# A change to a kernel

A Trainium2 kernel in raw Bass. Each change is traced through the code before it is run; then its result is given, and at the end why.

## The inputs

From the reference program:

~~~python
kernel_name = 'mk_prb_d2_jaxref_r8_9d6a14'
~~~

The reference program's inputs, by name, type and shape:

~~~text
L0_attn_x: float32 [32, 256, 128]
L0_attn_rby: float32 [3]
L0_attn_Wq: float32 [128, 128]
L0_attn_bq: float32 [128]
L0_attn_Wk: float32 [128, 128]
L0_attn_bk: float32 [128]
L0_attn_Wv: float32 [128, 128]
L0_attn_bv: float32 [128]
L0_attn_Wo: float32 [128, 128]
L0_attn_bo: float32 [128]
L0_attn_ln_gamma: float32 [128]
L0_attn_ln_beta: float32 [128]
L0_ffn_Wg: float32 [128, 8]
L0_ffn_W1: float32 [8, 128, 256]
L0_ffn_W2: float32 [8, 256, 128]
L1_attn_qkv_w: float32 [384, 128]
L1_attn_qkv_b: float32 [384]
L1_attn_proj_w: float32 [128, 128]
L1_attn_proj_b: float32 [128]
L1_attn_projection_matrix: float32 [64, 8]
L1_ffn_router_W: float32 [2, 128, 6]
L1_ffn_router_b: float32 [2, 6]
L1_ffn_gate_bias: float32 [2, 6]
L1_ffn_exp_Wup: float32 [6, 128, 128]
L1_ffn_exp_bup: float32 [6, 128]
L1_ffn_exp_Wg: float32 [6, 128, 128]
L1_ffn_exp_bg: float32 [6, 128]
L1_ffn_exp_Wdown: float32 [6, 128, 128]
L1_ffn_exp_bdown: float32 [6, 128]
L1_ffn_share_Wup: float32 [128, 256]
L1_ffn_share_bup: float32 [256]
L1_ffn_share_Wg: float32 [128, 128]
L1_ffn_share_bg: float32 [128]
L1_ffn_share_Wdown: float32 [128, 128]
L1_ffn_share_bdown: float32 [128]
L1_ffn_norm_w: float32 [2, 128]
~~~

## The kernel

This version passes the check below. Parts that the changes do not touch are left out, as marked.

~~~python
import math
from contextlib import ExitStack
import concourse.bass as bass
from concourse import mybir
F32 = mybir.dt.float32
F32R = mybir.dt.float32r
I32 = mybir.dt.int32
ALU = mybir.AluOpType
ACT = mybir.ActivationFunctionType
AX = mybir.AxisListType
P = 128
SEQ = 256
# ... lines 13 to 21 left out
BASE = 32
# ... lines 23 to 199 left out
def choice_block(nc, core):
    with ExitStack() as ctx:
# ... lines 202 to 221 left out
        ps = ctx.enter_context(nc.psum_tensor("c_ps", [P, 512], F32))
# ... lines 223 to 255 left out
                own.link(dve.tensor_tensor(cand_i[:, :], best_i[:, :], bit_i[:, :], ALU.bitwise_or))
                dve.tensor_scalar(junk[:, :], pt[:, :], cand_i[:, :].bitcast(F32), 0.0, ALU.is_ge, ALU.add,
                                  accum_out=count[:, :]).then_inc(counted, 1)
                dve.wait_ge(summed, i + 1 + BASE)
                own.link(dve.tensor_scalar(hit_i[:, :], ps_n[:, 0:1], float(CAP), bit_f[:, 0:1], ALU.is_ge, ALU.mult))
                own.step(dve.tensor_tensor(best_i[:, :], best_i[:, :], hit_i[:, :], ALU.bitwise_or))
                own.step(dve.tensor_scalar(bit_i[:, :], bit_i[:, :], 1, None, ALU.logical_shift_right))
                own.step(dve.tensor_scalar(bit_f[:, :], bit_f[:, :], 0.5, None, ALU.mult))
                dve.wait_ge(bits_own, i * 5 + 5 + BASE)
            dve.tensor_scalar(junk[:, :], pt[:, :], best_i[:, :].bitcast(F32), 0.0, ALU.is_gt, ALU.add,
                              accum_out=count[:, :]).then_inc(counted1, 1)
            dve.wait_ge(summed1, 1 + BASE)
            c.link(dve.tensor_scalar(left[:, :], ps_n[:, 0:1], -1.0, float(CAP), ALU.mult, ALU.add))
            c.link(dve.tensor_scalar(key[:, :], pt[:, :], best_i[:, :].bitcast(F32), None, ALU.is_equal))
            c.link(dve.tensor_tensor(key[:, :], key[:, :], field(core, "rev_index"), ALU.mult))
            c.link(dve.memset(bit_f[:, :], float(1 << (INDEX_BITS - 1))))
            with dve.Fori(0, INDEX_BITS) as i:
                own = Chain(dve, ties_own, i * 4)
                own.link(dve.tensor_tensor(cand_f[:, :], best_f[:, :], bit_f[:, :], ALU.add))
                dve.tensor_scalar(junk[:, :], key[:, :], cand_f[:, :], 0.0, ALU.is_ge, ALU.add,
                                  accum_out=count[:, :]).then_inc(counted2, 1)
                dve.wait_ge(summed2, i + 1 + BASE)
                own.link(dve.tensor_scalar(hit_f[:, :], ps_n[:, 0:1], left[:, 0:1], bit_f[:, 0:1], ALU.is_ge, ALU.mult))
                own.step(dve.tensor_tensor(best_f[:, :], best_f[:, :], hit_f[:, :], ALU.add))
                own.step(dve.tensor_scalar(bit_f[:, :], bit_f[:, :], 0.5, None, ALU.mult))
                dve.wait_ge(ties_own, i * 4 + 4 + BASE)
            c.link(dve.tensor_scalar(key[:, :], key[:, :], best_f[:, :], None, ALU.is_ge))
            c.link(dve.tensor_scalar(junk[:, :], pt[:, :], best_i[:, :].bitcast(F32), None, ALU.is_gt))
            dve.tensor_tensor(junk[:, :], junk[:, :], key[:, :], ALU.add).then_inc(chosen, 1)
            dve.wait_ge(back, 1 + BASE)
            c.link(dve.tensor_copy(flat(sel), ps[:, :]))
            c.link(dve.tensor_tensor(a[:, :, :], probs[:, :, :], sel[:, :, :], ALU.mult))
            c.link(dve.scalar_tensor_tensor(flat(a), flat(sel), -1.0, flat(a), ALU.add, ALU.add))
            c.link(dve.tensor_reduce(row[:, :], a[:, :, :], AX.X, ALU.max))
            c.link(dve.tensor_scalar(row[:, :], row[:, :], 0.0, -4.0, ALU.is_ge, ALU.mult))
            c.link(dve.tensor_tensor(work[:, :, :], probs[:, :, :], over(row), ALU.add))
            c.link(dve.tensor_tensor(a[:, :, :], a[:, :, :], work[:, :, :], ALU.max))
            c.link(dve.tensor_reduce(row[:, :], a[:, :, :], AX.X, ALU.max))
            c.link(dve.tensor_tensor(work[:, :, :], a[:, :, :], over(row), ALU.is_equal))
            c.link(dve.tensor_tensor(work[:, :, :], work[:, :, :],
                                     field(core, "rev_expert").unsqueeze(1).broadcast_to([P, TILES, E0]), ALU.mult))
            c.link(dve.tensor_reduce(row2[:, :], work[:, :, :], AX.X, ALU.max))
            c.link(dve.tensor_tensor(work[:, :, :], work[:, :, :], over(row2), ALU.is_equal))
            c.link(dve.tensor_tensor(core.gates[:, :, :], work[:, :, :], over(row), ALU.mult))
        @block.scalar
        def _(act):
            act.wait_ge(shifted, 1 + BASE)
            act.activation(work[:, :, :], work[:, :, :], ACT.Exp).then_inc(exped, 1)
        @block.tensor
        def _(pe):
            same = field(core, "same_expert")
            pe.wait_ge(probs_ready, 1 + BASE)
            for q in range(4):
                last = pe.transpose(ps[:, q * P:(q + 1) * P],
                                    probs[:, 16 * q:16 * q + 16, :].rearrange("p t e -> p (t e)"), ident)
            last.then_inc(turned, 1)
            with pe.Fori(0, VALUE_BITS) as i:
                pe.wait_ge(counted, i + 1 + BASE)
                pe.matmul(ps_n[:, 0:1], same, count[:, :], start=True, stop=True).then_inc(summed, 1)
            pe.wait_ge(counted1, 1 + BASE)
            pe.matmul(ps_n[:, 0:1], same, count[:, :], start=True, stop=True).then_inc(summed1, 1)
            with pe.Fori(0, INDEX_BITS) as i:
                pe.wait_ge(counted2, i + 1 + BASE)
                pe.matmul(ps_n[:, 0:1], same, count[:, :], start=True, stop=True).then_inc(summed2, 1)
            pe.wait_ge(chosen, 1 + BASE)
            for q in range(4):
                last = pe.transpose(ps[:, q * P:(q + 1) * P], junk[:, q * P:(q + 1) * P], ident)
            last.then_inc(back, 1)
class Batch:
    def __init__(self, n, par):
        self.n, self.par = n, par
def over_periods(eng, slot):
    def period(b, at=lambda n: Batch(n, n % 2), steady=False):
        four = [at(b + d) if steady or 0 <= b + d < BATCH else None for d in (-1, 0, 1, 2)]
        for u in range(8):
            slot(u, *four)
    for b in (-2, -1, 0):
        period(b)
    with eng.Fori(0, (BATCH - 4) // 2) as i:
        for par in (1, 0):
# ... lines 336 to 345 stand in the diff
    with ExitStack() as ctx:
        sb = lambda name, shape, dt=F32: ctx.enter_context(nc.sbuf_tensor(name, shape, dt))
        sem = lambda name: based(nc, ctx, name)
        pb = lambda name, cols: ctx.enter_context(nc.psum_tensor(name, [P, cols], F32))
        G = HEADS // 4
        pe_t = sb("a_pe_t", [P, SEQ])
        pe_bo = sb("a_pe_bo", [P, 2, P])
        ang = sb("a_ang", [P, SEQ])
        turns = sb("a_turns", [P, SEQ])
        small = sb("a_small", [P, 16])
        bq = sb("a_bq", [P, 4])
        bk = sb("a_bk", [P, 4])
        gamma = sb("a_gamma", [P, P])
        wo = sb("a_wo", [P, P])
        xpt = sb("a_xpt", [P, 2, SEQ])
        full = sb("a_full", [P, 2, SEQ])
        upper = sb("a_upper", [P, 2, SEQ], F32R)
        qs = sb("a_qs", [P, 2, G, SEQ], F32R)
        qm = sb("a_qm", [P, G, SEQ], F32R)
        ks = sb("a_ks", [P, G, SEQ], F32R)
        kz = sb("a_kz", [P, 2, G, 4, SEQ], F32R)
        vs = sb("a_vs", [P, 2, 2, HEADS, 32])
        mx = sb("a_mx", [P, 2, 2, HEADS])
        mx_hi = sb("a_mx_hi", [P, 2, HEADS], F32R)
        mrow = sb("a_mrow", [P, 2, HEADS, 32])
        ex = sb("a_ex", [P, 2, 4, SEQ])
        ot = sb("a_ot", [P, G, SEQ])
        rec = sb("a_rec", [P, 2, HEADS])
        at = sb("a_at", [P, 2, HEADS, HD])
        att = sb("a_att", [P, 2, P])
        xpb = sb("a_xpb", [P, 2, P])
        y = sb("a_y", [P, 2, P])
        st = sb("a_st", [P, 2, 6])
        mv = sb("a_mv", [P, 2, 2])
        ve = sb("a_ve", [P, 2])
        rstd = sb("a_rstd", [P, 2])
        z = sb("a_z", [P, 2, P])
        ps_a = [pb(f"a_ps_a{u}", 512) for u in range(2)]
        ps_s = [pb(f"a_ps_s{u}", 1024) for u in range(2)]
        ps_o = [pb(f"a_ps_o{u}", 512) for u in range(2)]
        setup, pe_ready, pe_turned, pe_bo_ready = sem("a_setup"), sem("a_pe_ready"), sem("a_pe_turned"), sem("a_pe_bo_ready")
        split, kz_in = sem("a_split"), [sem(f"a_kz_in{u}") for u in range(2)]
        reduced, dve_set, zeroed = sem("a_reduced"), sem("a_dve_set"), sem("a_zeroed")
        xpt_ready, projected, full_ready = sem("a_xpt_ready"), sem("a_projected"), sem("a_full_ready")
        upper_ready = sem("a_upper_ready")
        v_made, v_ready = sem("a_v_made"), sem("a_v_ready")
        rows_made, max_done = sem("a_rows_made"), sem("a_max_done")
        mx_own, mrow_ready = sem("a_mx_own"), sem("a_mrow_ready")
        m_turned, qm_ready = sem("a_m_turned"), sem("a_qm_ready")
        scored, exped, av_done = sem("a_scored"), sem("a_exped"), sem("a_av_done")
        ot_ready = sem("a_ot_ready")
        o_turned, rec_ready, at_ready = sem("a_o_turned"), sem("a_rec_ready"), sem("a_at_ready")
        at_turned, att_ready, out_made = sem("a_at_turned"), sem("a_att_ready"), sem("a_out_made")
        xn_own, xpb_ready, y_ready = sem("a_xn_own"), sem("a_xpb_ready"), sem("a_y_ready")
        st_ready, mv_ready = sem("a_st_ready"), sem("a_mv_ready")
        ve_ready, rstd_ready, z_ready, z_own, stored = (sem("a_ve_ready"), sem("a_rstd_ready"), sem("a_z_ready"),
                                                        sem("a_z_own"), sem("a_stored"))
        nc.all_engine_barrier()
        block = ctx.enter_context(nc.Block())
        ident = field(core, "ident")
        rby = field(core, "rby")
        red, blue, yellow = rby[:, 0:1], rby[:, 1:2], rby[:, 2:3]
        factor, eps, tmp = small[:, 0:1], small[:, 1:2], small[:, 2:3]
        TENSION = 0.0
        SIN_QUARTER = 0.1
        SIN_HALF = 0.1 * math.sin(2.0 * math.pi * 0.5)
        @block.gpsimd
        def _(pool):
            c = Chain(pool, setup)
            c.link(pool.memset(small[:, 8:9], -0.5))
            c.link(pool.tensor_scalar(small[:, 3:4], red, TENSION * HD, float(HD), ALU.mult, ALU.add))
            c.link(pool.tensor_tensor(small[:, 4:5], small[:, 3:4], small[:, 8:9], ALU.pow))
            c.link(pool.tensor_scalar(small[:, 5:6], red, 0.1, 1.0, ALU.mult, ALU.add))
            c.link(pool.tensor_scalar(small[:, 6:7], blue, 0.05, None, ALU.mult))
            c.link(pool.tensor_tensor(small[:, 5:6], small[:, 5:6], small[:, 6:7], ALU.add))
            c.link(pool.tensor_scalar(small[:, 6:7], yellow, 0.15, None, ALU.mult))
            c.link(pool.tensor_tensor(small[:, 5:6], small[:, 5:6], small[:, 6:7], ALU.add))
            c.link(pool.tensor_tensor(factor, small[:, 5:6], small[:, 4:5], ALU.mult))
            c.link(pool.tensor_scalar(bq[:, :], field(core, "bq"), factor, None, ALU.mult))
            c.link(pool.tensor_scalar(bk[:, :], field(core, "bk"), field(core, "ones_k"), None, ALU.add))
# ... lines 426 to 444 left out
            def upper_half(p, s):
                pool.wait_ge(full_ready, 8 * p.n + s + 1 + BASE)
# ... lines 447 to 474 left out
            def slot(u, t, b, r, p):
# ... lines 476 to 486 left out
            over_periods(pool, slot)
# ... lines 488 to 503 left out
                sp.wait_ge(kz_in[pair], 64 * BATCH + BASE)
        @block.vector
        def _(dve):
            c = Chain(dve, reduced)
            c.link(dve.tensor_scalar(small[:, 9:10], yellow, SIN_QUARTER, 1.0, ALU.mult, ALU.add))
            c.link(dve.reciprocal(small[:, 10:11], small[:, 9:10]))
            c.link(dve.tensor_scalar(small[:, 11:12], field(core, "inv_base"), small[:, 10:11], None, ALU.mult))
            c.link(dve.tensor_scalar(ang[:, :], field(core, "positions"), small[:, 11:12], field(core, "phase"), ALU.mult, ALU.add))
            c.link(dve.tensor_scalar(turns[:, :], ang[:, :], 1.0 / (2.0 * math.pi), 12582912.0, ALU.mult, ALU.add))
            c.link(dve.tensor_scalar(turns[:, :], turns[:, :], -12582912.0, None, ALU.add))
            c.link(dve.scalar_tensor_tensor(ang[:, :], turns[:, :], -6.28125, ang[:, :], ALU.mult, ALU.add))
            c.link(dve.scalar_tensor_tensor(ang[:, :], turns[:, :], 6.28125 - 2.0 * math.pi, ang[:, :], ALU.mult, ALU.add))
            c.link(dve.tensor_scalar(ang[:, :], ang[:, :], 3.1415925, -3.1415925, ALU.min, ALU.max))
            c.link(dve.memset(kz[:, :, :, :, :].bitcast(F32), 0.0))
            dve.wait_ge(pe_turned, 1 + BASE)
            dve.tensor_tensor(pe_bo[:, :, :], ps_a[0][:, 0:SEQ].rearrange("p (t d) -> p t d", t=2),
                              field(core, "bo").unsqueeze(1).broadcast_to([P, 2, P]), ALU.add).then_inc(dve_set, 1)
            dve.wait_ge(zeroed, 3 + BASE)
            def halve(p, s):
                g, isk = s % 4, s < 4
                dve.wait_ge(upper_ready, 8 * p.n + s + 1 + BASE)
                if s in (0, 2):
                    dve.wait_ge(kz_in[s // 2], 64 * p.n + BASE)
                out = ks[:, g] if isk else qs[:, p.par, g]
                dve.scalar_tensor_tensor(out, upper[:, s % 2].bitcast(F32), field(core, "lo_k" if isk else "lo_q"),
                                         full[:, s % 2], ALU.mult, ALU.add).then_inc(split, 1)
            def values(r, t, place):
                dve.wait_ge(v_made, 2 * r.n + t + 1 + BASE)
                dve.wait_ge(av_done, 8 * r.n - 8 + BASE)
                dve.tensor_tensor(vs[:, r.par, t, :, 0:HD], ps_a[place % 2][:, 0:P].rearrange("p (h d) -> p h d", d=HD),
                                  field(core, "bv").rearrange("p (h d) -> p h d", d=HD), ALU.add).then_inc(v_ready, 1)
            def maxima(r, s, place):
                g, t, jp = s // 4, s // 2 % 2, s % 2
                dve.wait_ge(rows_made, 16 * r.n + s + 1 + BASE)
                dve.tensor_reduce(mx[:, r.par, t, 4 * g + 2 * jp:4 * g + 2 * jp + 2],
                                  ps_a[place % 2][:, :].rearrange("p (h k) -> p h k", h=2), AX.X, ALU.max).then_inc(max_done, 1)
            def max_rows(r):
                dve.wait_ge(max_done, 16 * r.n + 16 + BASE)
                dve.tensor_scalar(mx_hi[:, :, :], mx[:, r.par], -1.0, None, ALU.mult).then_inc(mx_own, 1)
                dve.wait_ge(mx_own, r.n + 1 + BASE)
                dve.wait_ge(m_turned, 2 * r.n + BASE)
                dve.tensor_copy(mrow[:, :, :, 24], mx_hi[:, :, :].bitcast(F32)).then_inc(mrow_ready, 1)
                dve.scalar_tensor_tensor(mrow[:, :, :, 25], mx[:, r.par], -1.0, mx_hi[:, :, :].bitcast(F32),
                                         ALU.mult, ALU.subtract).then_inc(mrow_ready, 1)
            def fold(b, half):
                dve.wait_ge(m_turned, 2 * b.n + half + 1 + BASE)
                dve.wait_ge(scored, 8 * b.n - 4 + 4 * half + BASE)
                dve.tensor_tensor(qm[:, 2 * half:2 * half + 2, :], ps_o[0][:, :].rearrange("p (g q) -> p g q", g=2),
                                  qs[:, b.par, 2 * half:2 * half + 2, :].bitcast(F32), ALU.add).then_inc(qm_ready, 1)
            def norm(b, t):
                ps = ps_o[1][:, :].rearrange("p (h r) -> p h r", r=32)
                dve.wait_ge(o_turned, 2 * b.n + t + 1 + BASE)
                dve.reciprocal(rec[:, t, :], ps[:, :, HD]).then_inc(rec_ready, 1)
                dve.wait_ge(rec_ready, 2 * b.n + t + 1 + BASE)
                dve.wait_ge(at_turned, b.n + BASE)
                dve.tensor_tensor(at[:, t], ps[:, :, 0:HD], rec[:, t, :].unsqueeze(2).broadcast_to([P, HEADS, HD]),
                                  ALU.mult).then_inc(at_ready, 1)
            def sum_y(b):
                dve.wait_ge(xpb_ready, b.n + 1 + BASE)
                dve.wait_ge(out_made, b.n + 1 + BASE)
                dve.tensor_tensor(y[:, :, :], ps_o[1][:, 256:512].rearrange("p (t d) -> p t d", t=2), xpb[:, :, :],
                                  ALU.add).then_inc(y_ready, 1)
                dve.wait_ge(y_ready, b.n + 1 + BASE)
                for t in range(2):
                    dve.bn_stats(st[:, t, :], y[:, t]).then_inc(st_ready, 1)
                dve.wait_ge(st_ready, 2 * b.n + 2 + BASE)
                carry_wait(core, dve)
                for t in range(2):
                    dve.bn_aggr(mv[:, t, :], st[:, t, :]).then_inc(mv_ready, 1)
            def make_z(b):
                dve.wait_ge(rstd_ready, b.n + 1 + BASE)
                dve.wait_ge(stored, b.n + BASE)
                for t in range(2):
                    dve.tensor_scalar(z[:, t], y[:, t], mv[:, t, 0:1], rstd[:, t:t + 1],
                                      ALU.subtract, ALU.mult).then_inc(z_ready, 1)
            def slot(u, t, b, r, p):
                if u == 0 and b:
                    fold(b, 1)
                if u == 0 and r:
                    halve(r, 7)
# ... lines 584 to 591 stand in the diff
                    norm(t, u)
                if t and u == 3:
                    sum_y(t)
                if t and u == 5:
                    make_z(t)
                if r and u == 5:
                    max_rows(r)
                if r and u == 7:
                    fold(r, 0)
            over_periods(dve, slot)
        @block.scalar
        def _(act):
            act.wait_ge(reduced, 9 + BASE)
            act.activation(pe_t[:, :], ang[:, :], ACT.Sin).then_inc(pe_ready, 1)
            act.wait_ge(setup, 18 + BASE)
            def biased(p, s, place):
                g, isk = s % 4, s < 4
                act.wait_ge(projected, 8 * p.n + s + 1 + BASE)
                act.wait_ge(split, 8 * p.n + s - 1 + BASE)
                act.activation(full[:, s % 2], ps_a[place % 2][:, 0:SEQ], ACT.Identity,
                               bias=(bk if isk else bq)[:, g:g + 1], scale=1.0 if isk else factor).then_inc(full_ready, 1)
            def exp(b, u):
                act.wait_ge(scored, 8 * b.n + u + 1 + BASE)
                act.wait_ge(av_done, 8 * b.n + u - 1 + BASE)
                act.activation(ex[:, u % 2], ps_s[u % 2][:, :].rearrange("p (j q) -> p j q", j=4), ACT.Exp).then_inc(exped, 1)
            def move_o(b, half):
                act.wait_ge(av_done, 8 * b.n + 4 * half + 4 + BASE)
                act.wait_ge(o_turned, 2 * b.n + BASE)
                act.activation(ot[:, 2 * half:2 * half + 2], ps_o[half][:, :].rearrange("p (g q) -> p g q", g=2),
                               ACT.Copy).then_inc(ot_ready, 1)
            def move_at(t):
                act.wait_ge(at_turned, t.n + 1 + BASE)
                act.activation(att[:, :, :].rearrange("p t d -> p (t d)"), ps_o[1][:, 0:256], ACT.Copy).then_inc(att_ready, 1)
            def slot(u, t, b, r, p):
                if u == 0 and t:
                    move_o(t, 1)
                for kind, s, place in uses(u, r, p)[0]:
                    if kind == "P":
                        biased(p, s, place)
                if b:
                    exp(b, u)
                if u == 2 and t:
                    move_at(t)
                if u == 4 and b:
                    move_o(b, 0)
            over_periods(act, slot)
        @block.tensor
        def _(pe):
            pe.wait_ge(pe_ready, 1 + BASE)
            for t in range(2):
                last = pe.transpose(ps_a[0][:, t * P:(t + 1) * P], pe_t[:, t * P:(t + 1) * P], ident)
            last.then_inc(pe_turned, 1)
            pe.wait_ge(setup, 18 + BASE)
            pe.wait_ge(dve_set, 1 + BASE)
            def bank(r, p, place, order):
                if place >= 2:
                    kind, s = order[place - 2][0], int(order[place - 2][1:])
                    if kind == "P":
# ... lines 650 to 659 stand in the diff
                pe.wait_ge(xpt_ready, p.n + 1 + BASE)
                pe.matmul(ps[:, 0:SEQ], w[:, g * P:(g + 1) * P], xpt[:, p.par], start=True, stop=True).then_inc(projected, 1)
            def values(r, t, ps):
                pe.matmul(ps[:, 0:P], xpt[:, r.par, t * P:(t + 1) * P], field(core, "wv"),
                          start=True, stop=True).then_inc(v_made, 1)
            def rows(r, s, ps):
                g, t, jp = s // 4, s // 2 % 2, s % 2
                if s % 4 == 0:
                    pe.wait_ge(split, 8 * r.n + 5 + g + BASE)
                    pe.wait_ge(kz_in[g // 2], 64 * r.n + 64 + BASE)
                pe.matmul(ps[:, :], qs[:, r.par, g, t * P:(t + 1) * P],
                          kz[:, r.par, g, 2 * jp:2 * jp + 2, :], start=True, stop=True).then_inc(rows_made, 1)
            def turn_max(r, half):
                pe.wait_ge(mrow_ready, 2 * r.n + 2 + BASE)
                if half == 0:
                    pe.wait_ge(ot_ready, 2 * r.n - 1 + BASE)
                else:
                    pe.wait_ge(qm_ready, 2 * r.n + 1 + BASE)
                for g in range(2):
                    for t in range(2):
                        h = 4 * (2 * half + g)
                        last = pe.transpose(ps_o[0][:, (2 * g + t) * P:(2 * g + t + 1) * P],
                                            mrow[:, t, h:h + 4, :].rearrange("p h r -> p (h r)"), ident)
                last.then_inc(m_turned, 1)
            def scores(b, u):
                g, kt = u // 2, u % 2
                pe.wait_ge(qm_ready, 2 * b.n + g // 2 + 1 + BASE)
                pe.wait_ge(exped, 8 * b.n + u - 1 + BASE)
                for j in range(4):
                    last = pe.matmul(ps_s[u % 2][:, j * SEQ:(j + 1) * SEQ], kz[:, b.par, g, j, kt * P:(kt + 1) * P],
                                     qm[:, g, :], start=True, stop=True)
                last.then_inc(scored, 1)
            def weighted(b, u):
                g, kt = u // 2, u % 2
                pe.wait_ge(exped, 8 * b.n + u + 1 + BASE)
                if u == 0:
                    pe.wait_ge(v_ready, 2 * b.n + 2 + BASE)
                    pe.wait_ge(qm_ready, 2 * b.n + 2 + BASE)
                if u == 4:
                    pe.wait_ge(y_ready, b.n + BASE)
                at_g = slice(SEQ * (g % 2), SEQ * (g % 2) + SEQ)
                for j in range(4):
                    last = pe.matmul(ps_o[g // 2][32 * j:32 * j + 32, at_g], vs[:, b.par, kt, 4 * g + j, :],
                                     ex[:, u % 2, j, :], start=kt == 0, stop=kt == 1)
                last.then_inc(av_done, 1)
            def turn_o(b, t):
                pe.wait_ge(ot_ready, 2 * b.n + 2 + BASE)
                if t == 1:
                    pe.wait_ge(at_ready, 2 * b.n + 1 + BASE)
                for g in range(G):
                    last = pe.transpose(ps_o[1][:, g * P:(g + 1) * P], ot[:, g, t * P:(t + 1) * P], ident)
                last.then_inc(o_turned, 1)
            def turn_at(b):
                pe.wait_ge(at_ready, 2 * b.n + 2 + BASE)
                for t in range(2):
                    last = pe.transpose(ps_o[1][:, t * P:(t + 1) * P], at[:, t].rearrange("p h d -> p (h d)"), ident)
                last.then_inc(at_turned, 1)
            def output(b):
                pe.wait_ge(att_ready, b.n + 1 + BASE)
                for t in range(2):
                    last = pe.matmul(ps_o[1][:, 256 + t * P:256 + (t + 1) * P], att[:, t], wo[:, :], start=True, stop=True)
                last.then_inc(out_made, 1)
            def slot(u, t, b, r, p):
                here, order = uses(u, r, p)
                if u == 0 and t:
                    weighted(t, 7)
                if u == 0 and b:
                    turn_max(b, 1)
                for kind, s, place in here:
                    if kind == "P":
                        project(p, s, bank(r, p, place, order))
                if b:
                    scores(b, u)
# ... lines 733 to 740 stand in the diff
                    if u < 2:
                        turn_o(t, u)
                    if u == 2:
                        turn_at(t)
                    if u == 3:
                        output(t)
                if r and u == 6:
                    turn_max(r, 0)
            over_periods(pe, slot)
def expert_block(nc, core):
    with ExitStack() as ctx:
        sb = lambda name, shape, dt=F32: ctx.enter_context(nc.sbuf_tensor(name, shape, dt))
        sem = lambda name: based(nc, ctx, name)
        pb = lambda name, cols: ctx.enter_context(nc.psum_tensor(name, [P, cols], F32))
        N = GROUP * P
        hid = sb("e_hid", [P, 2, 2, N])
        w1_hi = sb("e_w1_hi", [P, E0, 2, P], F32R)
        w1_lo = sb("e_w1_lo", [P, E0, 2, P], F32R)
        x_hi = sb("e_x_hi", [P, 2, N], F32R)
        x_lo = sb("e_x_lo", [P, 2, N], F32R)
        acc = sb("e_acc", [P, 2, GROUP, P])
        gate = sb("e_gate", [P, 2, GROUP, E0])
        ps_h = [pb(f"e_ps_h{u}", 512) for u in range(4)]
        ps_y = [pb(f"e_ps_y{u}", 512) for u in range(2)]
        gate_ready, h_made, h_ready, y_made = sem("e_gate_ready"), sem("e_h_made"), sem("e_h_ready"), sem("e_y_made")
        acc_step, stored = sem("e_acc_step"), sem("e_stored")
        w_hi_ready, w_lo_ready, x_hi_ready, x_lo_ready = (sem("e_w_hi_ready"), sem("e_w_lo_ready"), sem("e_x_hi_ready"),
                                                          sem("e_x_lo_ready"))
        nc.all_engine_barrier()
        block = ctx.enter_context(nc.Block())
        ROUNDS = TILES // GROUP // 2
        w1 = field(core, "w1").rearrange("p (e f n) -> p e f n", e=E0, f=2)
        w2 = field(core, "w2").rearrange("p (e f n) -> p e f n", e=E0, f=2)
        @block.gpsimd
        def _(pool):
            with pool.Fori(0, ROUNDS) as i:
                for u in range(2):
                    n = 2 * i + u
                    group = core.xnt[:, bass.ds(n * N, N)]
                    pool.wait_ge(h_made, 16 * n - 16 + BASE)
                    carry_wait(core, pool)
                    pool.tensor_copy(x_hi[:, u], group).then_inc(x_hi_ready, 1)
                    pool.wait_ge(x_hi_ready, n + 1 + BASE)
                    carry_wait(core, pool)
                    pool.tensor_tensor(x_lo[:, u], group, x_hi[:, u].bitcast(F32), ALU.subtract).then_inc(x_lo_ready, 1)
        @block.tensor
        def _(pe):
            def hidden(n, n_side, e):
                pe.wait_ge(x_lo_ready, n + 1 + BASE)
                for f in range(2):
                    pe.wait_ge(h_ready, (16 * n + 2 * e + f - 3 if e >= 2 else 16 * n) + BASE)
                    product(pe, ps_h[2 * (e % 2) + f][:, :], (w1_hi[:, e, f, :], w1_lo[:, e, f, :]),
                            (x_hi[:, n_side], x_lo[:, n_side])).then_inc(h_made, 1)
            def output(n, e):
                pe.wait_ge(h_ready, 16 * n + 2 * e + 2 + BASE)
                pe.wait_ge(acc_step, (32 * n + 4 * e - 4 if e >= 1 else 32 * n) + BASE)
                for t in range(GROUP):
                    for f in range(2):
                        last = pe.matmul(ps_y[e % 2][:, t * P:(t + 1) * P], hid[:, e % 2, f, t * P:(t + 1) * P],
                                         w2[:, e, f, :], start=f == 0, stop=f == 1)
                last.then_inc(y_made, 1)
            pe.wait_ge(w_lo_ready, E0 + BASE)
            with pe.Fori(0, ROUNDS) as i:
                for u in range(2):
                    n = 2 * i + u
                    for e in range(E0 + 1):
                        if e < E0:
                            hidden(n, u, e)
                        if e >= 1:
                            output(n, e - 1)
        @block.scalar
        def _(act):
            with act.Fori(0, ROUNDS) as i:
                for u in range(2):
                    n = 2 * i + u
                    for e in range(E0):
                        for f in range(2):
                            act.wait_ge(h_made, 16 * n + 2 * e + f + 1 + BASE)
                            act.wait_ge(y_made, (8 * n + e - 1 if e >= 2 else 8 * n) + BASE)
                            act.activation(hid[:, e % 2, f, :], ps_h[2 * (e % 2) + f][:, :], ACT.Gelu).then_inc(h_ready, 1)
# ... lines 821 to 845 left out
def second_block(nc, core, out_dram):
    with ExitStack() as ctx:
# ... lines 848 to 948 left out
        def over_runs(eng, head, slot):
            def window(run, nxt, then):
                for k in range(TAIL, STEPS):
                    slot(k, None, run, nxt)
                for k in range(TAIL):
                    slot(k, run, nxt, then)
            start = Run(0, 0)
            head(start)
            for k in range(TAIL):
                slot(k, None, start, Run(0, 1))
# ... lines 959 to 967 left out
        def _(pool):
# ... lines 969 to 998 left out
            def slot(k, prev, run, nxt):
# ... lines 1000 to 1023 left out
            over_runs(pool, head, slot)
# ... lines 1025 to 1036 left out
        def _(dve):
# ... lines 1038 to 1178 left out
            def slot(k, prev, run, nxt):
# ... lines 1180 to 1207 left out
            over_runs(dve, head, slot)
        @block.scalar
        def _(act):
# ... lines 1211 to 1247 left out
            def slot(k, prev, run, nxt):
# ... lines 1249 to 1273 left out
            over_runs(act, head, slot)
        @block.tensor
        def _(pe):
# ... lines 1277 to 1406 left out
            def slot(k, prev, run, nxt):
# ... lines 1408 to 1453 left out
            over_runs(pe, head, slot)
# ... lines 1455 to 1541 left out
def kernel(**inputs):
# ... lines 1543 to 1551 left out
    x = nc.dram_tensor("x_dram", (TILES * P, P), F32, kind="ExternalInput").ap()
    pack = nc.dram_tensor("pack_dram", (P, PACK + PACK_0), F32, kind="ExternalInput").ap()
    out = nc.dram_tensor("out_dram", (TILES * P, P), F32, kind="ExternalOutput").ap()
# ... lines 1555 to 1557 left out
~~~

## The check

Each version is built for the chip and then run in the instruction-level simulator with its race detector on. The run must end, and the outputs must be finite and agree with the reference within bounds. A version can fail by a data race, a semaphore race, a deadlock, NaN or inf, wrong values, a read of memory that it has not written, or a refusal by the build. The simulator fills memory that was never written with NaN and refuses most reads of bytes that still belong to an earlier tile.

## Change 1, to the kernel above

~~~diff
--- before.py
+++ after.py
@@ -336,10 +336,9 @@
             period(2 - par, lambda n: Batch(2 * i + n, n % 2), steady=True)
     for b in range(BATCH - 3, BATCH + 1):
         period(b)
-USES = [["P0", "R0", "R1", "R2"], ["P1", "R3", "R4", "R5"], ["P2", "V0", "V1", "R6", "R7"], ["P3", "R8", "R9", "R10"],
-        ["P4", "R11", "R12", "R13"], ["P5", "R14", "R15"], ["P6"], ["P7"]]
+USES = [['P0', 'R2', 'R3', 'R4'], ['P1', 'R5', 'R6'], ['P2', 'V0', 'V1', 'R7', 'R8'], ['P3', 'R9', 'R10', 'R11'], ['P4', 'R12', 'R13', 'R14'], ['P5', 'R15'], ['P6', 'N0'], ['P7', 'N1']]
 def uses(u, r, p):
-    here = [[x for x in slot if (p if x[0] == "P" else r)] for slot in USES]
+    here = [[x for x in slot if (p if x[0] in "PN" else r)] for slot in USES]
     start = sum(len(slot) for slot in here[:u])
     return [(x[0], int(x[1:]), start + k) for k, x in enumerate(here[u])], [x for slot in here for x in slot]
 def attention_block(nc, core):
@@ -584,8 +583,8 @@
                 for kind, s, place in uses(u, r, p)[0]:
                     if kind == "V":
                         values(r, s, place)
-                    if kind == "R":
-                        maxima(r, s, place)
+                    if kind in "RN":
+                        maxima(r if kind == "R" else p, s, place)
                 if u >= 1 and p:
                     halve(p, u - 1)
                 if t and u < 2:
@@ -650,10 +649,10 @@
                         pe.wait_ge(full_ready, 8 * p.n + s + 1 + BASE)
                     if kind == "V":
                         pe.wait_ge(v_ready, 2 * r.n + s + 1 + BASE)
-                    if kind == "R":
-                        pe.wait_ge(max_done, 16 * r.n + s + 1 + BASE)
+                    if kind in "RN":
+                        pe.wait_ge(max_done, 16 * (r if kind == "R" else p).n + s + 1 + BASE)
                 elif r:
-                    pe.wait_ge(full_ready, 8 * r.n + 7 + place + BASE)
+                    pe.wait_ge(max_done, 16 * r.n + 3 + place + BASE)
                 return ps_a[place % 2]
             def project(p, s, ps):
                 g, w = s % 4, field(core, "wk" if s < 4 else "wq")
@@ -733,8 +732,8 @@
                 for kind, s, place in here:
                     if kind == "V":
                         values(r, s, bank(r, p, place, order))
-                    if kind == "R":
-                        rows(r, s, bank(r, p, place, order))
+                    if kind in "RN":
+                        rows(r if kind == "R" else p, s, bank(r, p, place, order))
                 if u >= 1 and b:
                     weighted(b, u - 1)
                 if t:
~~~

### Trace

1. The diff, hunk by hunk.
 - `USES`: R0 and R1 leave the list, N0 joins slot 6 and N1 slot 7, and R2 to R15 are spread over slots 0 to 5. This touches the order on `ps_a[0]` and `ps_a[1]`.
 - `uses`: N entries are kept when `p` exists, and places are renumbered.
 - DVE slot: `maxima` takes batch `p` for N. It touches `mx`, `rows_made`, `max_done`.
 - PE `bank`, place >= 2: an N predecessor waits on `max_done` with `p.n`.
 - PE `bank`, place < 2: the wait changes from `full_ready, 8 * r.n + 7 + place` to `max_done, 16 * r.n + 3 + place`.
 - PE slot: `rows` takes batch `p` for N. It touches `qs`, `kz`, `split`, `kz_in`, `rows_made`.

2. Place counts. Full period, old: 4+4+5+4+4+3+1+1 = 26. New: 4+3+5+4+4+2+2+2 = 26. Both are even, and place 0 is bank 0 and place 1 is bank 1 in each period. The first period is b = -2, where `four` is (-3, -2, -1, 0): only p = Batch(0) exists. Its new list is P0, P1, P2, P3, P4, P5, P6, N0, P7, N1: 10 places, even. Parity carries over.

3. Coverage of the 16 maxima. Slots 0 to 5 hold R2-R4, R5-R6, R7-R8, R9-R11, R12-R14, R15: fourteen. With N0 and N1 in the period before, that makes 16. `max_rows(r)` runs in DVE slot 5 after the loop over uses, so after R15, and waits `16 * r.n + 16`. N0 of the next batch comes in slot 6, later on the same queue. The order in which DVE issues the maxima is monotone across batches, and PE issues the rows in the same order. The counts close.

4. Does N0 have its operands in slot 6? `rows(p, 0)` has s % 4 == 0 and waits `split` >= 8n+5. `halve(p, u - 1)` gives halve 4 in DVE slot 5, so the count 8n+5 is reached before DVE slot 6. That covers `ks` group 0 (s = 0) and `qs` group 0 (s = 4). It also waits `kz_in[0]` >= 64n+64. The DMAs that raise it stand in left-out lines. They need halves 0 and 1, from slots 1 and 2. In period -2 no batch b exists whose scores could be awaited; for later periods the printed lines do not give the DMA's own waits. N1 has s = 1, so `rows` itself waits for nothing, but it follows N0 on PE and uses the same g = 0, and those waits are already passed.

5. Does `mx` collide? N writes `mx[:, p.par, ...]`, while `max_rows(r)` reads `mx[:, r.par]`. p.n = r.n + 1, so the parities differ. The earlier user of that half, batch b, was read by `max_rows(b)` a period before, and `fold(b, 0)` then waited on `m_turned`, which PE raises behind its wait on `mrow_ready`. Closed by the par index against r, and by that wait against batch b.

6. Walk of period -2 on the banks (values without BASE).
 - P0 at place 0 and P1 at place 1: `r` is None, so no wait in `bank`.
 - P2 to P6 at places 2 to 6: each waits `full_ready` for the P two places back. ACT raises it after `split` >= s-1, which DVE gives with a slot of lag.
 - N0 at place 7: order[5] is P5, wait `full_ready` >= 6. Bank 1.
 - P7 at place 8: order[6] is P6, wait `full_ready` >= 7. Bank 0. ACT's `biased(p, 6)` needs `split` >= 5, already met.
 - N1 at place 9: order[7] is N0, wait `max_done` >= 1. DVE issues that maxima first thing in its slot 6, waiting only for `rows_made` >= 1.
 DVE then does halve 5 in slot 6, N1's maxima (waits `rows_made` >= 2) and halve 6 in slot 7. The period can end with `max_done` at 2.

7. Period -1: `four` is (-2, -1, 0, 1), so r = Batch(0), p = Batch(1). Places: P0 is 0, R2 is 1, R3 is 2. In PE slot 0, t and b are None, so the first call is `project(p, 0, bank(r, p, 0, order))`. Place is 0 and `r` exists, so the line is `pe.wait_ge(max_done, 16 * r.n + 3 + place + BASE)` with r.n = 0: `max_done` >= 3.

8. What does count 3 mean here? The convention is checked on the passing lines: the place >= 2 branch waits `16 * r.n + s + 1` for maximum s, so count 3 is maximum s = 2, R2. The old constant agrees with the convention: old place 24 was P6 and place 25 was P7, and `8 * r.n + 7 + place` gives 7 and 8, the counts after P6 and P7. In the new order the preceding uses give only N0 and N1, counts 1 and 2. The new line asks for count 3 at place 0 and 4 at place 1.

9. Can anything raise `max_done` from 2 to 3 while PE is parked? The only printed increment is in `maxima`. `max_rows` waits exactly 16 per batch, with sixteen maxima per batch, so the passing counts leave no room for another incrementer. DVE in period -1, slot 0: `halve(r, 7)`, then R2's maxima with `dve.wait_ge(rows_made, 16 * r.n + s + 1 + BASE)`, that is `rows_made` >= 3. `rows_made` stands at 2. The third comes from `rows(r, 2, ...)`, which PE issues after `project(p, 0, ...)` in the same slot, since the P loop precedes the V/R/N loop. PE waits for DVE, DVE waits for PE. The instructions on the PE queue behind the wait cannot be reached.

10. Does BASE shift this away? The semaphores come from `based`, and every printed wait adds BASE to a real count, such as `pe.wait_ge(pe_ready, 1 + BASE)` for one increment. The offset is the same on both sides, so the missing increment stays missing.

11. Place 1 in the same period would repeat the fault: `rows(r, 2, bank(..., 1, ...))` waits for `max_done` >= 4, maximum 3, whose rows come at place 2. Independently of place 0 it also closes a cycle.

12. Remaining place. P0 reuses bank 0, whose last use is P7, drained by ACT with `full_ready` = 8. The new line no longer names `full_ready`, so ordering of P0's write after ACT's read of P7 would have to come some other way. This is never reached, because the wait in step 7 does not pass. The other engines end up behind it: ACT waits for `projected` of batch 1.

13. Weighing. The cycle in steps 7 to 9 is met at the first instruction of PE in period -1 and holds on every schedule. Before it, period -2 shows no unordered access in the printed lines. The missing `full_ready` wait lies behind the stuck instruction. The forecast is a deadlock between PE on `max_done` and DVE on `rows_made`.

Verdict before the run: it deadlocks (chance of passing: 3 in 100).

### Result

The version deadlocked.

~~~text
DeadlockException: Deadlock detected!
simulate(): machine quiescent with 10 timeline(s) still parked — deadlock:
  Core 0: PE waits for DVE, DVE waits for PE.
  The program has branches, so an instruction said to be still to come may never run.
  Core 0: PE is stuck at I-2934 (EventSemaphore, just before kernel.py:660): a_max_done (Sem150) is 34 and must be >= 35. DVE I-1718 (TensorReduce, kernel.py:537) would add 1, but DVE is stuck at it; 93 more instructions would add to it.
  Core 0: DVE is stuck at I-1718 (TensorReduce, kernel.py:537): a_rows_made (Sem149) is 34 and must be >= 35. PE I-2937 (Matmult, kernel.py:669) would add 1, but comes 2 instructions after I-2934, where PE is stuck; 93 more instructions would add to it.
  Core 0: PL is stuck at I-1185 (EventSemaphore, just before kernel.py:448): a_full_ready (Sem145) is 40 and must be >= 41. ACT I-2463 (Activation, kernel.py:610) would add 1, but comes 1 instruction after I-2462, where ACT is stuck; 39 more instructions would add to it.
  Core 0: SP is stuck at I-1645 (EventSemaphore, just before kernel.py:500): a_split (Sem137) is 40 and must be >= 42. DVE I-1729 (TensorScalarPtr, kernel.py:527) would add 1, bu
~~~

## Trying a fix

Steps 7 to 9, with steps 11 and 12, found it. With BASE 32, `a_max_done` 34 against 35 is count 2 against 3; DVE parks on `a_rows_made` 34. A repair can name P7 (`full_ready`) at place 0 and N1 (`max_done`) at place 1. The message is cut at SP.

~~~diff
--- before.py
+++ after.py
@@ -652,6 +652,8 @@
                     if kind in "RN":
                         pe.wait_ge(max_done, 16 * (r if kind == "R" else p).n + s + 1 + BASE)
+                elif r and place == 0:
+                    pe.wait_ge(full_ready, 8 * r.n + 8 + BASE)
                 elif r:
-                    pe.wait_ge(max_done, 16 * r.n + 3 + place + BASE)
+                    pe.wait_ge(max_done, 16 * r.n + 2 + BASE)
                 return ps_a[place % 2]
             def project(p, s, ps):
~~~

The last two places are P7 on bank 0 and N1 on bank 1, in the first period as in full ones, so counts 8 and 2 name the banks' last readers. Both are raised without PE's next period. The risk is N0 waiting for `kz_in[0]` in slot 6: a left-out DMA wait for all scores of batch b would close a new cycle. It likely waits only for its pair's scores. Chance of passing: 82 in 100.

The patched version passed the check.

The run confirms that the deadlock is gone and that the guess on the left-out wait for `kz_in[0]` did no harm; the patched version was not run on a chip. The patch cures the fault: each early place waits for its own bank's last reader, P7 or N1, and for nothing later. It keeps the change's `USES` whole. The two waits were not tested apart.

## Why change 1 failed

The deciding rule comes from the code: a bank of `ps_a` may be reused once its last reader is done, and the wait for that reader must not depend, directly or through another engine, on an instruction behind the wait on its own queue. Before the change `USES` ended in P6 and P7, so `8 * r.n + 7 + place` named the last reader of each bank, in period -2 as in full periods. The constant 3 instead fits an order that would end in N2 and N3, which this `USES` does not have.

A chip would hang as well: the Trainium skill's page on debugging hangs lists unsatisfiable semaphore waits as a cause.

The trace in hindsight. The forecast was right by the real cause, and steps 7 to 9 decided it. The result bears out step 10, although `based` is left out. Step 4 rested on left-out DMA lines for `kz_in[0]`; N0's maximum completed in period -2 of the failing run, and the patched version ran the later periods to the end. The same wait at place 1, in step 11, was not reached in the failing run; the patched version meets it with N1's count, 2. The missing `full_ready` wait of step 12 was not reached either; the patched version supplies it at place 0, with P7's count, 8.

To carry over. When a reordered list of bank uses is paired with a hand-written wait for the first places of the next period, recompute that wait from the last reader of each bank, starting with the first partial period, and check that its increment does not depend, directly or through another engine, on an instruction behind the wait.
